# A change to a kernel

A Trainium2 kernel in raw Bass. Each change is traced through the code before it is run; then its result is given, and at the end why.

## The inputs

From the reference program:

~~~python
kernel_name = 'mk_xattn_ffn_d2_seqx_r8_4cc5ed'
~~~

The reference program's inputs, by name, type and shape:

~~~text
x: float32 [32, 128, 128]
ctx_1024: float32 [32, 128, 128]
mask_BxSxS2_ik1: int32 [32, 128, 128]
L0_xattn_Wq: float32 [128, 128]
L0_xattn_Wk: float32 [128, 128]
L0_xattn_Wv: float32 [128, 128]
L0_xattn_Wo: float32 [128, 128]
L0_ffn_W1: float32 [512, 128]
L0_ffn_b1: float32 [512]
L0_ffn_W2: float32 [128, 512]
L0_ffn_b2: float32 [128]
L1_xattn_Wq: float32 [128, 128]
L1_xattn_bq: float32 [128]
L1_xattn_Wk: float32 [32, 128]
L1_xattn_bk: float32 [32]
L1_xattn_Wv: float32 [32, 128]
L1_xattn_bv: float32 [32]
L1_xattn_Wo: float32 [128, 128]
L1_xattn_bo: float32 [128]
L1_xattn_ln_g: float32 [128]
L1_xattn_ln_b: float32 [128]
L1_ffn_wg_red: float32 [16, 128]
L1_ffn_wg: float32 [8, 16]
L1_ffn_w1: float32 [8, 128, 512]
L1_ffn_b1: float32 [8, 512]
L1_ffn_w2: float32 [8, 512, 128]
L1_ffn_b2: float32 [8, 128]
~~~

## The kernel

This version passes the check below. Parts that the changes do not touch are left out, as marked.

~~~python
from contextlib import ExitStack
import numpy as np
import concourse.bass as bass
from concourse import mybir
ALU = mybir.AluOpType
ACT = mybir.ActivationFunctionType
AX = mybir.AxisListType
F32 = mybir.dt.float32
BF16 = mybir.dt.bfloat16
F16 = mybir.dt.float16
I32 = mybir.dt.int32
B, S, D = 32, 128, 128
HEADS, DK = 16, 8
KV1 = 4
FF = 512
FC = FF // 128
EXPERTS, GATE = 8, 16
QUARTERS = 4
HQ = HEADS // QUARTERS
PAIR = 2 * S
# ... lines 21 to 26 left out
TERMS = 96
ROWS = TERMS + 3
VW = DK + 1
VP = 3 * VW
# ... lines 31 to 36 stand in the diff
    with ctx:
        def sb(name, shape, dt=F32):
            return ctx.enter_context(nc.sbuf_tensor(name, shape, dt))
        sems = {}
        def sem(name):
            if name not in sems:
                sems[name] = ctx.enter_context(nc.semaphore(name))
            return sems[name]
        def count(value):
            return max(value, 0) if isinstance(value, int) else value
        bank = [ctx.enter_context(nc.psum_tensor(f"bank{i}", [128, 512], F32)) for i in range(8)]
        SCORE = bank[0:2]
# ... lines 49 to 55 stand in the diff
        negI = sb("negI", [128, 128], BF16)
        upper = sb("upper", [128, 128], BF16)
        cosT = sb("cosT", [128, 128])
# ... lines 59 to 66 left out
        F1 = sb("F1", [128, FF])
        F1b = sb("F1b", [128, FC])
        F2 = sb("F2", [128, FC, 128])
# ... lines 70 to 76 stand in the diff
        ctxT = [sb(f"ctxT{i}", [128, PAIR]) for i in range(2)]
        adj = [sb(f"adj{i}", [128, 2, 128], I32) for i in range(2)]
        mask = sb("mask", [128, BODY, 128], BF16)
# ... lines 80 to 84 left out
        xnT = sb("xnT", [128, 512])
        rotA = [sb(f"rotA{i}", [128, PAIR]) for i in range(2)]
        rotB = [sb(f"rotB{i}", [128, PAIR]) for i in range(2)]
# ... lines 88 to 95 stand in the diff
        negmax = sb("negmax", [128, 2, HEADS])
        negrest = sb("negrest", [128, HEADS])
        negp = sb("negp", [128, 8, HEADS], BF16)
# ... lines 99 to 111 left out
        fxn = sb("fxn", [128, 2, 128])
        fxnT = sb("fxnT", [128, 2, PAIR])
        hT = sb("hT", [128, 2, FC, PAIR])
# ... lines 115 to 137 stand in the diff
            (eye[:], a["eye"]), (W0[:], a["W0"].rearrange("n e m -> e n m")),
            (cosT[:], a["cosT"]), (sinT[:], a["sinT"]),
            (eyeb[:], a["eyeb"]), (negI[:], a["negI"]), (upper[:], a["upper"]),
            (W1Q[:], a["W1Q"]), (W1K[:], a["W1K"]), (W1V[:], a["W1V"]), (W1O[:], a["W1O"]),
            (cols[:, 0:4], a["cols"]),
            (rowsb[:, 0, 0:32], a["bv"].partition_broadcast(128)),
            (rowsb[:, 1, :], a["bo"].partition_broadcast(128)),
            (rowsb[:, 2, :], a["b2"].partition_broadcast(128)),
# ... lines 146 to 152 stand in the diff
        ]
        X_CHUNKS = 4
        LOADED = 16 * len(loads)
# ... lines 156 to 166 left out
        def pair(k):
            return body["i"] * (BODY // 2) + k // 2
        def parity(k):
# ... lines 170 to 175 stand in the diff
        def _(sp):
            for c in range(X_CHUNKS):
                w = B // X_CHUNKS
                sp.dma_start(X[:, c * w:(c + 1) * w, :], xd[:, c * w:(c + 1) * w, :]).then_inc(sem("x_loaded"), 16)
# ... lines 180 to 185 stand in the diff
                    return value if isinstance(value, int) else sp.snap(value)
                def load_ctx(k):
                    p, b = pair(k), parity(k)
                    before, column, row = known(p - 1), known(p * PAIR), known(p * 2)
                    sp.wait_ge(sem(f"v_projected{L}"), count(before))
                    sp.dma_start(ctxT[b][:], ctxd[:, bass.ds(column, PAIR)]).then_inc(sem(f"ctx_loaded{L}{b}"), 16)
                    if L:
                        sp.wait_ge(sem("mask_made"), count(before))
                        sp.dma_start(adj[b][:], maskd[:, bass.ds(row, 2), :]).then_inc(sem(f"adj_loaded{b}"), 16)
# ... lines 195 to 212 left out
                if L == 0:
                    sp.wait_ge(sem("stacks_cleared"), count(4))
# ... lines 215 to 217 left out
                def step(t, j):
                    if j % 2 == 0 and not (isinstance(t, int) and t + 4 >= B):
                        load_ctx(j + 4)
                    if j % 2 == 0 and not (isinstance(t, int) and (t == 0 or t + 2 >= B)):
                        stack(j + 2)
                    if not (isinstance(t, int) and t + 1 >= B):
                        max_rows(t + 1, ((j + 1) // 2) % 2, (j + 1) % 2)
# ... lines 225 to 234 stand in the diff
            def quantize_sums():
                for i in range(2):
                    pe.wait_ge(sem("abs_summed"), count(i + 1))
                    nc.tensor.matmul(MISC[i][:, 0:1], ones[:], qred[:, i:i + 1], start=True, stop=True).then_inc(sem("abs_total"), 1)
                pe.wait_ge(sem("gate_unit"), count(5))
                nc.tensor.transpose(MISC[2][0:GATE, 0:EXPERTS], wgs[:, 1, :], eye[0:EXPERTS, 0:EXPERTS]).then_inc(sem("gate_T"), 1)
# ... lines 241 to 243 left out
            def attention(L):
                n_kv = (HEADS, KV1)[L]
                WQ, WK, WV, WO = ((W0[:, 0, :], W0[:, 2, :], W0[:, 4, :], W0[:, 5, :]) if L == 0 else
                                  (W1Q[:], W1K[:], W1V[:], W1O[:]))
                def xn_transposes(p, first=False):
                    pe.wait_ge(sem(f"xn_ready{L}"), count(2 * (p + 1)))
                    pe.wait_ge(sem(f"k_bank_read{L}" if first else f"v_split{L}"), count(p if first else 3 * (p - 1)))
                    for b in range(2):
                        mm = nc.tensor.transpose(MISC[0][:, b * S:(b + 1) * S], xn[:, b, :], eye[:])
                    mm.then_inc(sem(f"xn_transposed{L}"), 1)
                def project_q(p):
                    pe.wait_ge(sem(f"xnT_ready{L}"), count(p + 1))
                    nc_ = MISC[1]
                    mm = nc.tensor.matmul(nc_[:, 0:PAIR], WQ, xnT[:, 0:PAIR], start=True, stop=True)
                    if L == 0:
                        mm = nc.tensor.matmul(nc_[:, PAIR:2 * PAIR], W0[:, 1, :], xnT[:, 0:PAIR], start=True, stop=True)
                    mm.then_inc(sem(f"q_projected{L}"), 1)
                def project_k(k):
# ... lines 262 to 264 left out
                    mm = nc.tensor.matmul(MISC[2][0:m, 0:PAIR], WK, ctxT[b][:], start=True, stop=True)
                    if L == 0:
                        mm = nc.tensor.matmul(MISC[2][:, PAIR:2 * PAIR], W0[:, 3, :], ctxT[b][:], start=True, stop=True)
                    mm.then_inc(sem(f"k_projected{L}"), 1)
                def project_v(p, b):
                    m = n_kv * DK
                    for h in range(2):
                        mm = nc.tensor.matmul(MISC[0][:, h * 128:h * 128 + m], ctxT[b][:, h * S:(h + 1) * S], WV,
                                              start=True, stop=True)
                    mm.then_inc(sem(f"v_projected{L}"), 1)
                def scores(t, c, pb, tb, mj, k):
# ... lines 276 to 286 left out
                    for i in range(HQ):
                        h = c * HQ + i
                        kv = h if L == 0 else c
                        mm = nc.tensor.matmul(o[:, i * 128:(i + 1) * 128], Qs[pb][0:TERMS, h, tb * S:(tb + 1) * S],
# ... lines 291 to 412 left out
            def ffn():
                def transposes(p, b):
                    pe.wait_ge(sem("f_xn_ready"), count(2 * (p + 1)))
                    pe.wait_ge(sem("f_xnT_ready"), count(p - 1))
                    for h in range(2):
                        mm = nc.tensor.transpose(bank[b][:, h * S:(h + 1) * S], fxn[:, h, :], eye[:])
                    mm.then_inc(sem("f_transposed"), 1)
                def up(p, b):
                    pe.wait_ge(sem("f_xnT_ready"), count(p + 1))
                    for c in range(FC):
                        pe.wait_ge(sem("f_relu"), count(FC * p + c - FC + 1))
                        nc.tensor.matmul(bank[2 + c][:, 0:PAIR], F1[:, c * 128:(c + 1) * 128], fxnT[:, b, :],
                                         start=True, stop=True).then_inc(sem("f_up"), 1)
                def down(p, b):
                    pe.wait_ge(sem("f_relu"), count(FC * (p + 1)))
                    for h in range(2):
                        pe.wait_ge(sem("f_bank_read"), count(2 * p + h - 1))
                        for c in range(FC):
                            mm = nc.tensor.matmul(bank[6 + h][:, 0:128], hT[:, b, c, h * S:(h + 1) * S], F2[:, c, :],
                                                  start=(c == 0), stop=(c == FC - 1))
                        mm.then_inc(sem("f_down"), 1)
                def step(p, b, last):
                    if last < 2:
                        transposes(p + 2, b)
                    if last < 1 or last == 2:
                        pass
                    if not last == 3:
                        up(p + 1, 1 - b)
                    down(p, b)
# ... lines 442 to 446 left out
                with pe.Fori(1, PAIRS // 2 - 1) as i:
                    for b in range(2):
                        step(i * 2 + b, b, 0)
# ... lines 450 to 495 stand in the diff
            def attention(L):
                def evac_xnT(p):
                    act.wait_ge(sem(f"xn_transposed{L}"), count(p + 1))
                    act.wait_ge(sem(f"q_projected{L}"), count(p))
                    nc.scalar.copy(xnT[:, 0:PAIR], MISC[0][:, 0:PAIR]).then_inc(sem(f"xnT_ready{L}"), 1)
# ... lines 501 to 539 left out
                def step(t, j):
                    first = isinstance(t, int) and t == 0
                    for c in range(QUARTERS):
                        exps(t, c)
                    if not first:
                        evac_out(t, j)
                    if j % 2 == 1 and L and not (isinstance(t, int) and t + 3 >= B):
                        biased(j + 3, 0)
                        biased(j + 3, 1)
                    if not (isinstance(t, int) and t + 1 >= B):
                        evac_max(t + 1, (j + 1) % 2, j % 2 == 0)
                    if j % 2 == 0 and not (isinstance(t, int) and t + 4 >= B):
                        evac_xnT(pair(j) + 2)
                body_loop(act, step)
                evac_out(B, 0)
            def ffn():
                def step(p, b):
                    act.wait_ge(sem("f_transposed"), count(p + 1))
                    act.wait_ge(sem("f_up"), count(FC * (p - 1)))
                    nc.scalar.copy(fxnT[:, b, :], bank[b][:, 0:PAIR]).then_inc(sem("f_xnT_ready"), 1)
# ... lines 560 to 571 left out
                with act.Fori(1, PAIRS // 2 - 1) as i:
                    for b in range(2):
# ... lines 574 to 610 stand in the diff
            def attention(L):
                def cut(k, which):
# ... lines 613 to 626 left out
                    nc.gpsimd.tensor_tensor(pc[0:m, 1, :], f, h, ALU.subtract).then_inc(sem(f"{nm}_pieces{L}"), 1)
                    pool.wait_ge(sem(f"{nm}_pieces{L}"), 5 * p + 3)
                    nc.gpsimd.tensor_tensor(r, f, h, ALU.subtract).then_inc(sem(f"{nm}_pieces{L}"), 1)
                    pool.wait_ge(sem(f"{nm}_pieces{L}"), 5 * p + 4)
                    nc.gpsimd.tensor_tensor(pc[0:m, 2, :], r, pc[0:m, 1, :], ALU.subtract).then_inc(sem(f"{nm}_pieces{L}"), 1)
                def low(t, c):
                    pool.wait_ge(sem(f"exp_done{L}"), count(2 * (4 * t + c + 1)))
                    pool.wait_ge(sem(f"pv_done{L}"), count(4 * t + c - 3))
                    nc.gpsimd.tensor_tensor(Pl[:, c, :], P32[:, c, :], Ph[:, c, :], ALU.subtract).then_inc(sem(f"low_even{L}"), 1)
                if L == 0:
# ... lines 637 to 643 stand in the diff
                    cut(2 * p, 1)
                def step(t, j):
                    low(t, 0)
                    if L and not (isinstance(t, int) and t == 0):
                        out_rstd(t)
                    if j % 2 == 0 and not (isinstance(t, int) and t + 4 >= B):
                        rstd_of(f"xn_ready{L}", pair(j) + 2, 2, mv, rstd)
                    if j % 2 == 0 and not (isinstance(t, int) and (t == 0 or t + 2 >= B)):
                        cut(j + 2, 1)
                    low(t, 2)
                    if j % 2 == 1 and not (isinstance(t, int) and t + 3 >= B):
                        cut(j + 3, 0)
                def out_rstd(t):
                    pool.wait_ge(sem("out_norm1"), count(4 * t))
                    pool.wait_ge(sem("out_centred"), count(t - 1))
                    nc.gpsimd.tensor_tensor(orstd[:], omv[:, 1:2], powers[:, 5:6], ALU.add).then_inc(sem("out_rstd"), 1)
# ... lines 660 to 665 left out
            rstd_of("f_xn_ready", 0, 2, mv, rstd)
            with pool.Fori(1, PAIRS) as p:
# ... lines 668 to 674 stand in the diff
                for i in range(n):
                    nc.vector.bn_stats(st_[:, i, :], src(i)).then_inc(sem(name + "_stats"), 1)
                dve.wait_ge(sem(name + "_stats"), index * 2 * n + n)
                dve.sem_inc(sem("stats_seen"), 1)
                for i in range(n):
                    nc.vector.bn_aggr(mv_[:, i, :], st_[:, i, :]).then_inc(sem(name + "_stats"), 1)
            def norm_apply(name, index, n, src, mv_, rs_, dst):
                dve.wait_ge(sem(name + "_rstd"), count(2 * (index + 1)))
                for i in range(n):
# ... lines 684 to 691 stand in the diff
            for i in range(2):
                nc.vector.memset(Ks[i][TERMS:ROWS, :, :], 1.0).then_inc(sem("stacks_cleared"), 1)
# ... lines 694 to 700 stand in the diff
            for i, w in enumerate(FW):
                dve.wait_ge(sem("abs_total"), count(i + 1))
                nc.vector.tensor_scalar(qgam[:, i:i + 1], MISC[i][:, 0:1], 1.0 / (FF * D), 1e-5, ALU.mult, ALU.add).then_inc(sem(f"quant{i}"), 1)
                dve.wait_ge(sem(f"quant{i}"), 1)
                nc.vector.reciprocal(qred[:, i:i + 1], qgam[:, i:i + 1]).then_inc(sem(f"quant{i}"), 1)
                dve.wait_ge(sem(f"quant{i}"), 2)
                nc.vector.tensor_scalar(w, w, qred[:, i:i + 1], 1.0, ALU.mult, ALU.min).then_inc(sem(f"quant{i}"), 1)
                dve.wait_ge(sem(f"quant{i}"), 3)
                nc.vector.tensor_scalar(w, w, -1.0, BIG_ROUND, ALU.max, ALU.add).then_inc(sem(f"quant{i}"), 1)
# ... lines 710 to 724 left out
            def attention(L):
# ... lines 726 to 840 left out
                def step(t, j):
                    first = isinstance(t, int) and t == 0
                    ahead = not (isinstance(t, int) and t + 1 >= B)
# ... lines 844 to 883 left out
            def ffn():
# ... lines 885 to 890 left out
                def add(p):
                    for h in range(2):
                        dve.wait_ge(sem("f_down"), count(2 * p + h + 1))
                        x = X[:, p * 2 + h, :] if isinstance(p, int) else X[:, bass.ds(p * 2 + h, 1), :].rearrange("p o d -> p (o d)")
                        nc.vector.tensor_tensor(tmp[:, h, :], bank[6 + h][:, 0:128], rowsb[:, 2, :], ALU.add).then_inc(sem("f_bank_read"), 1)
                        dve.wait_ge(sem("f_bank_read"), 2 * p + h + 1)
                        nc.vector.tensor_tensor(x, x, tmp[:, h, :], ALU.add).then_inc(sem("f_added"), 1)
# ... lines 898 to 901 left out
                with dve.Fori(0, PAIRS - 3) as p:
                    norm(p + 3)
                    add(p)
# ... lines 905 to 955 stand in the diff
    c, s = np.cos(f).astype(np.float32), np.sin(f).astype(np.float32)
    cosT = np.zeros((DK, HEADS, S), np.float32)
# ... lines 958 to 965 left out
def kernel(**inputs):
# ... lines 967 to 970 left out
    order = by_component(HEADS)
# ... lines 972 to 980 left out
    arrays = {
# ... lines 982 to 987 left out
        "W1Q": g["L1_xattn_Wq"][order].T, "W1K": g["L1_xattn_Wk"][order1].T, "W1V": g["L1_xattn_Wv"].T, "W1O": g["L1_xattn_Wo"].T,
        "cols": cols, "bv": g["L1_xattn_bv"], "bo": g["L1_xattn_bo"], "b2": g["L0_ffn_b2"],
# ... lines 990 to 1004 stand in the diff
~~~

## The check

Each version is built for the chip and then run in the instruction-level simulator with its race detector on. The run must end, and the outputs must be finite and agree with the reference within bounds. A version can fail by a data race, a semaphore race, a deadlock, NaN or inf, wrong values, a read of memory that it has not written, or a refusal by the build. The simulator fills memory that was never written with NaN and refuses most reads of bytes that still belong to an earlier tile. The race detector takes semaphore waits and drains, with what follows from them, as order. Queue order serves between TensorE's matmuls and transposes, except in the row-tile case below; on another engine it does not order a compute instruction's write after an earlier compute instruction's read, whatever the distance. It also counts as data races, when nothing orders them, two engines on one PSUM bank and 32-partition quadrant, reads included; two matmuls from different row tiles of one tiling mode into one bank and quadrant; and two Pool instructions in which different Q7 cores both read or both write the same 16 partitions, the cores being counted from each operand's start partition. A wait on an engine's compute instruction covers its earlier compute instructions. Most reads of SBUF or PSUM bytes last written under another tensor's name are refused, padding included.

## Change 1, to the kernel above

~~~diff
--- before.py
+++ after.py
@@ -31,6 +31,11 @@
 SCALE = float(1.0 / np.sqrt(np.float32(DK)))
 MASKED = -float(2.0 ** 100)
 LN_EPS = 1e-5
+RW = 2 * D + 4
+SCORE_AT, TOKEN_AT = 2 * D, 2 * D + 1
+TOKENS = B * S
+BLOCKS = B + EXPERTS - 1
+TURNS = 3
 BIG_ROUND = 12582912.0
 def build(nc, a, out):
     ctx = ExitStack()
@@ -49,7 +54,8 @@
         SCORET = bank[2:4]
         PVOUT = bank[4]
         MISC = bank[5:8]
-        X = sb("X", [128, B, D])
+        XR = sb("XR", [128, B, RW])
+        X = XR[:, :, D:2 * D]
         eye = sb("eye", [128, 128])
         eyeb = sb("eyeb", [128, 128], BF16)
         ones = sb("ones", [128, 128])
@@ -70,7 +76,6 @@
         WG = sb("WG", [128, GATE])
         wgr = sb("wgr", [EXPERTS, GATE])
         M1 = sb("M1", [128, EXPERTS, FF])
-        M1b = sb("M1b", [128, EXPERTS, FC])
         M2 = sb("M2", [128, EXPERTS, FC, 128])
         M2b = sb("M2b", [128, EXPERTS, 128])
         rank = sb("rank", [128, EXPERTS])
@@ -88,8 +93,8 @@
         full = [sb(f"full{i}", [128, PAIR]) for i in range(2)]
         rest = [sb(f"rest{i}", [128, PAIR]) for i in range(2)]
         piece = [sb(f"piece{i}", [128, 3, PAIR], BF16) for i in range(2)]
-        Qs = [sb(f"Qs{i}", [ROWS, HEADS, PAIR], BF16) for i in range(2)]
-        Ks = [sb(f"Ks{i}", [ROWS, HEADS, PAIR], BF16) for i in range(2)]
+        Qs = [sb(f"Qs{i}", [128, HEADS, PAIR], BF16) for i in range(2)]
+        Ks = [sb(f"Ks{i}", [128, HEADS, PAIR], BF16) for i in range(2)]
         vfull = sb("vfull", [128, 2, 128])
         vrest = sb("vrest", [128, 2, 128])
         Vp = sb("Vp", [128, BODY, HEADS, 3, VW], BF16)
@@ -115,23 +120,46 @@
         tmp = sb("tmp", [128, 2, 128])
         qred = sb("qred", [128, 2])
         qgam = sb("qgam", [128, 2])
-        mxn = sb("mxn", [128, 4, 128])
-        mhT = sb("mhT", [128, 2, FC, 512])
-        my = sb("my", [128, 2, 128])
-        macc = sb("macc", [128, 4, 128])
-        xrT = sb("xrT", [GATE, 512])
+        def carve(tile, *widths):
+            flat = tile[:].rearrange("p h s -> p (h s)").bitcast(F32)
+            ends_ = np.cumsum(widths)
+            assert ends_[-1] <= flat.shape[1]
+            return [flat[:, int(e - w):int(e)] for e, w in zip(ends_, widths)]
+        *bh0, mxT0 = carve(Qs[0], FF, FF, FF, 512)
+        *bh, mxT1 = carve(Qs[1], FF, FF, FF, 512)
+        *bhT, by0 = carve(Ks[0], FF, FF, FF, D)
+        views = carve(Ks[1], *[D] * TURNS, *[RW - D] * TURNS, *[128] * TURNS, *[D] * TURNS)
+        XA, XB, bxT, by = (views[i * TURNS:(i + 1) * TURNS] for i in range(4))
+        mxT = [mxT0, mxT1]
+        xrT = [sb(f"xrT{i}", [GATE, 512]) for i in range(2)]
         wgT = sb("wgT", [GATE, EXPERTS])
         wgn = sb("wgn", [EXPERTS, 3])
         wgs = sb("wgs", [EXPERTS, 2, GATE])
-        lg = sb("lg", [128, 4, EXPERTS])
-        gtmp = sb("gtmp", [128, 4, EXPERTS])
-        gs = sb("gs", [128, 4, 4])
-        wt = sb("wt", [128, 4, EXPERTS])
-        mst = sb("mst", [128, 4, 6])
-        mmv = sb("mmv", [128, 4, 2])
-        mrs = sb("mrs", [128, 4])
+        mst = [sb(f"mst{i}", [128, 4, 6]) for i in range(2)]
+        mmv = [sb(f"mmv{i}", [128, 4, 2]) for i in range(2)]
+        mrs = [sb(f"mrs{i}", [128, 4]) for i in range(2)]
+        lg = sb("lg", [128, B, EXPERTS])
+        ex = sb("ex", [128, B, EXPERTS])
+        cand = sb("cand", [128, B, EXPERTS])
+        chosen = sb("chosen", [128, B, EXPERTS], BF16)
+        top = sb("top", [128, 3, B])
+        cnt = sb("cnt", [128, EXPERTS, B])
+        cum = sb("cum", [128, EXPERTS, B])
+        place = sb("place", [128, 2, EXPERTS * B])
+        zero = sb("zero", [128, EXPERTS * B])
+        ends = sb("ends", [128, 4, EXPERTS + 1])
+        slot = sb("slot", [128, B])
+        sloti = sb("sloti", [128, B], I32)
+        blk = sb("blk", [1, BLOCKS])
+        blkge = sb("blkge", [1, BLOCKS, EXPERTS - 1])
+        expf = sb("expf", [1, BLOCKS])
+        expert = sb("expert", [1, BLOCKS], I32)
+        pad = sb("pad", [128, RW])
+        before = sb("before", [128, 128], BF16)
+        onesb = sb("onesb", [128, 128], BF16)
+        M1b = sb("M1b", [128, EXPERTS, FF])
+        rows_d = nc.dram_tensor("expert_rows", [BLOCKS * 128, RW], F32, kind="Internal").ap()
         xd = a["x"].rearrange("b s d -> s b d")
-        od = out.rearrange("b s d -> s b d")
         maskd = a["mask"].rearrange("b q k -> q b k")
         ctxd = a["ctxT"]
         loads = [
@@ -146,7 +174,8 @@
             (F1[:], a["F1"]), (F1b[:], a["F1b"]), (F2[:], a["F2"].rearrange("(c p) n -> p c n", p=128)),
             (WG[:], a["WG"]), (wgr[:], a["wg"]),
             (rank[:], a["rank"].partition_broadcast(128)),
-            (M1b[:], a["M1b"]),
+            (M1b[:].rearrange("p e n -> p (e n)"), a["M1b"].rearrange("e n -> (e n)").partition_broadcast(128)),
+            (before[:], a["before"]), (blk[:], a["blk"].rearrange("(o n) -> o n", o=1)), (pad[:], a["pad"]),
             (M2b[:], a["M2b"].rearrange("e n -> (e n)").partition_broadcast(128)),
             (M1[:], a["M1"].rearrange("e p n -> p e n")),
             (M2[:], a["M2"].rearrange("e (c p) n -> p e c n", p=128)),
@@ -170,6 +199,14 @@
             return k // 2 % 2
         def turns(k):
             return body["i"] + k // 4 + 1
+        def block_loop(eng, step, first, end):
+            for j in range(first, 2 * TURNS):
+                step(j, j % TURNS, j // TURNS + 1)
+            with eng.Fori(2, BLOCKS // TURNS - 1) as i:
+                for r in range(TURNS):
+                    step(i * TURNS + r, r, i + 1)
+            for j in range(BLOCKS - TURNS, end):
+                step(j, j % TURNS, j // TURNS + 1)
         body["i"] = 0
         block = ctx.enter_context(nc.Block())
         @block.sync
@@ -180,6 +217,9 @@
                 if c == 0:
                     for dst, src in loads:
                         sp.dma_start(dst, src).then_inc(sem("weights_loaded"), 16)
+            sp.wait_ge(sem("weights_loaded"), LOADED)
+            sp.dma_start(rows_d.rearrange("(n p) w -> p n w", p=128), pad[:].unsqueeze(1).broadcast_to([128, BLOCKS, RW])
+                         ).then_inc(sem("rows_blank"), 16)
             def attention(L):
                 n_kv = (HEADS, KV1)[L]
                 def known(value):
@@ -225,10 +265,21 @@
                 body_loop(sp, step)
             attention(0)
             attention(1)
-            for g in range(B // 4):
-                sp.wait_ge(sem("out_ready"), count(g + 1))
-                sp.dma_start(od[:, 4 * g:4 * g + 4, :], X[:, 4 * g:4 * g + 4, :]).then_inc(sem("stored"), 16)
-            sp.wait_ge(sem("stored"), 16 * (B // 4))
+            def load_xn(j, r):
+                ahead = j - TURNS + 1
+                sp.wait_ge(sem("b_transposed"), count(ahead))
+                sp.dma_start(XA[r], rows_d[bass.ds(j * 128, 128), 0:D]).then_inc(sem(f"xa_loaded{r}"), 16)
+            def load_x(j, r, turn):
+                sp.wait_ge(sem(f"gone_out{r}"), count(16 * (turn - 1)))
+                sp.dma_start(XB[r], rows_d[bass.ds(j * 128, 128), D:RW]).then_inc(sem(f"xb_loaded{r}"), 16)
+            sp.wait_ge(sem("scattered"), 16 * B)
+            for j in range(TURNS):
+                load_xn(j, j)
+            def step(j, r, turn):
+                if not isinstance(j, int) or j + TURNS < BLOCKS:
+                    load_xn(j + TURNS, r)
+                load_x(j, r, turn)
+            block_loop(sp, step, 0, BLOCKS)
         @block.tensor
         def _(pe):
             pe.wait_ge(sem("weights_loaded"), LOADED)
@@ -450,46 +501,72 @@
                 step(PAIRS - 2, 0, 2)
                 step(PAIRS - 1, 1, 3)
                 pe.wait_ge(sem("f_bank_read"), count(2 * PAIRS))
-            def moe():
-                for g in range(B // 4):
-                    pe.wait_ge(sem("m_xn_ready"), count(4 * (g + 1)))
-                    pe.wait_ge(sem("m_gated"), count(0))
-                    if g:
-                        pe.wait_ge(sem("m_acc"), count(64 * g))
+            def gate():
+                G = B // 4
+                def transposes(g):
+                    pe.wait_ge(sem("m_xn_ready"), 4 * (g + 1))
+                    pe.wait_ge(sem("m_xT_ready"), count(g - 1))
                     for h in range(4):
-                        mm = nc.tensor.transpose(bank[0][:, h * S:(h + 1) * S], mxn[:, h, :], eye[:])
+                        mm = nc.tensor.transpose(bank[g % 2][:, h * S:(h + 1) * S], XR[:, 4 * g + h, 0:D], eye[:])
                     mm.then_inc(sem("m_transposed"), 1)
-                    pe.wait_ge(sem("m_xnT"), count(g + 1))
-                    nc.tensor.matmul(bank[1][0:GATE, :], WG[:], xnT[:], start=True, stop=True).then_inc(sem("m_red"), 1)
-                    pe.wait_ge(sem("m_redT"), count(g + 1))
+                def reduced(g):
+                    pe.wait_ge(sem("m_xT_ready"), g + 1)
+                    pe.wait_ge(sem("m_reduced_read"), count(g - 1))
+                    nc.tensor.matmul(bank[2 + g % 2][0:GATE, :], WG[:], mxT[g % 2], start=True, stop=True
+                                     ).then_inc(sem("m_reduced"), 1)
+                def logits(g):
+                    pe.wait_ge(sem("m_reduced_read"), g + 1)
+                    pe.wait_ge(sem("m_logits_read"), count(g - 1))
                     for h in range(4):
-                        mm = nc.tensor.matmul(bank[0][:, h * EXPERTS:(h + 1) * EXPERTS], xrT[:, h * S:(h + 1) * S], wgT[:],
-                                              start=True, stop=True)
+                        mm = nc.tensor.matmul(bank[4 + g % 2][:, h * EXPERTS:(h + 1) * EXPERTS],
+                                              xrT[g % 2][:, h * S:(h + 1) * S], wgT[:], start=True, stop=True)
                     mm.then_inc(sem("m_logits"), 1)
-                    def up(e):
-                        n = g * EXPERTS + e
+                for g in range(G + 2):
+                    if g < G:
+                        transposes(g)
+                    if 1 <= g <= G:
+                        reduced(g - 1)
+                    if g >= 2:
+                        logits(g - 2)
+                pe.wait_ge(sem("chosen_ready"), 1)
+                oh = chosen[:].rearrange("p t e -> p (t e)")
+                nc.tensor.matmul(bank[6][:, 0:B * EXPERTS], before[:], oh, start=True, stop=True).then_inc(sem("ranked"), 1)
+                nc.tensor.matmul(bank[7][:, 0:B * EXPERTS], onesb[:], oh, start=True, stop=True).then_inc(sem("ranked"), 1)
+            def experts():
+                def step(j, r, turn):
+                    n1, n2, p1 = (r + 1) % TURNS, (r + 2) % TURNS, (r - 1) % TURNS
+                    if not isinstance(j, int) or j + 2 < BLOCKS:
+                        pe.wait_ge(sem(f"xa_loaded{n2}"), 16 * (turn + (r + 2) // TURNS))
+                        pe.wait_ge(sem("b_xT_ready"), count(j + 2))
+                        nc.tensor.transpose(bank[0][:, 0:128], XA[n2], eye[:]).then_inc(sem("b_transposed"), 1)
+                    if not isinstance(j, int) or 0 <= j + 1 < BLOCKS:
+                        e = pe.value_load(expert[0:1, bass.ds(j + 1, 1)], min_val=0, max_val=EXPERTS - 1)
+                        pe.wait_ge(sem("b_xT_ready"), count(j + 2))
+                        pe.wait_ge(sem("b_biased"), count(j - 1))
+                        nc.tensor.matmul(bank[1 + n1][:], bxT[n1], M1[:, bass.ds(e, 1), :].rearrange("p o n -> p (o n)"),
+                                         start=True, stop=True).then_inc(sem("b_up"), 1)
+                    if not isinstance(j, int) or 0 <= j < BLOCKS:
+                        pe.wait_ge(sem("b_gelu"), count(j + 1))
+                        pe.wait_ge(sem("b_hT_ready"), count(j - 2))
                         for c in range(FC):
-                            pe.wait_ge(sem("m_gelu"), count(FC * n + c - 3))
-                            nc.tensor.matmul(bank[2 + c][:], M1[:, e, c * 128:(c + 1) * 128], xnT[:],
-                                             start=True, stop=True).then_inc(sem("m_up"), 1)
-                    def down(e):
-                        n = g * EXPERTS + e
-                        pe.wait_ge(sem("m_gelu"), count(FC * (n + 1)))
-                        for h in range(4):
-                            pe.wait_ge(sem("m_bank_read"), count(4 * n + h - 1))
-                            for c in range(FC):
-                                mm = nc.tensor.matmul(bank[6 + h % 2][:, 0:128], mhT[:, e % 2, c, h * S:(h + 1) * S],
-                                                      M2[:, e, c, :], start=(c == 0), stop=(c == FC - 1))
-                            mm.then_inc(sem("m_down"), 1)
-                    up(0)
-                    for e in range(EXPERTS):
-                        if e + 1 < EXPERTS:
-                            up(e + 1)
-                        down(e)
+                            mm = nc.tensor.transpose(bank[4 + r][:, c * 128:(c + 1) * 128], bh[r][:, c * 128:(c + 1) * 128], eye[:])
+                        mm.then_inc(sem("b_h_transposed"), 1)
+                    if not isinstance(j, int) or 0 <= j - 1 < BLOCKS:
+                        e = pe.value_load(expert[0:1, bass.ds(j - 1, 1)], min_val=0, max_val=EXPERTS - 1)
+                        pe.wait_ge(sem("b_hT_ready"), count(j))
+                        pe.wait_ge(sem("b_y_read"), count(j - 1))
+                        for c in range(FC):
+                            mm = nc.tensor.matmul(bank[7][:, 0:D], bhT[p1][:, c * 128:(c + 1) * 128],
+                                                  M2[:, bass.ds(e, 1), c, :].rearrange("p o n -> p (o n)"),
+                                                  start=(c == 0), stop=(c == FC - 1))
+                        mm.then_inc(sem("b_down"), 1)
+                pe.wait_ge(sem("expert_ready"), 1)
+                block_loop(pe, step, -2, BLOCKS + 1)
             attention(0)
             ffn()
             attention(1)
-            moe()
+            gate()
+            experts()
         @block.scalar
         def _(act):
             act.wait_ge(sem("weights_loaded"), LOADED)
@@ -574,37 +651,52 @@
                         step(i * 2 + b + 2, b)
                         relus(i * 2 + b + 1, 1 - b)
                 relus(PAIRS - 1, 1)
-            def moe():
-                for g in range(B // 4):
-                    act.wait_ge(sem("m_transposed"), count(g + 1))
-                    act.wait_ge(sem("m_up"), count(FC * EXPERTS * g))
-                    nc.scalar.copy(xnT[:], bank[0][:]).then_inc(sem("m_xnT"), 1)
-                    act.wait_ge(sem("m_red"), count(g + 1))
-                    nc.scalar.copy(xrT[:], bank[1][0:GATE, :]).then_inc(sem("m_redT"), 1)
-                    act.wait_ge(sem("m_maxed"), count(g + 1))
-                    for h in range(4):
-                        nc.scalar.activation(gtmp[:, h, :], lg[:, h, :], ACT.Exp, bias=gs[:, h, 0:1],
-                                             accum_out=gs[:, h, 1:2]).then_inc(sem("m_exp"), 1)
-                    for e in range(EXPERTS):
-                        n = g * EXPERTS + e
-                        for c in range(FC):
-                            act.wait_ge(sem("m_up"), count(FC * n + c + 1))
-                            act.wait_ge(sem("m_down"), count(4 * (n - 1)))
-                            nc.scalar.activation(mhT[:, e % 2, c, :], bank[2 + c][:], ACT.Gelu, bias=M1b[:, e, c:c + 1]
-                                                 ).then_inc(sem("m_gelu"), 1)
+            def gate():
+                G = B // 4
+                for g in range(G + 1):
+                    if g < G:
+                        act.wait_ge(sem("m_transposed"), g + 1)
+                        act.wait_ge(sem("m_reduced"), count(g - 1))
+                        nc.scalar.copy(mxT[g % 2], bank[g % 2][:]).then_inc(sem("m_xT_ready"), 1)
+                    if g >= 1:
+                        act.wait_ge(sem("m_reduced"), g)
+                        act.wait_ge(sem("m_logits"), count(g - 2))
+                        nc.scalar.copy(xrT[(g - 1) % 2][:], bank[2 + (g - 1) % 2][0:GATE, :]).then_inc(sem("m_reduced_read"), 1)
+                act.wait_ge(sem("logits_centred"), 1)
+                nc.scalar.activation(ex[:], lg[:], ACT.Exp).then_inc(sem("gate_exp"), 1)
+            def experts():
+                def step(j, r, turn):
+                    n1, n2 = (r + 1) % TURNS, (r + 2) % TURNS
+                    if not isinstance(j, int) or j + 2 < BLOCKS:
+                        act.wait_ge(sem("b_transposed"), count(j + 3))
+                        act.wait_ge(sem("b_up"), count(j))
+                        nc.scalar.copy(bxT[n2], bank[0][:, 0:128]).then_inc(sem("b_xT_ready"), 1)
+                    if not isinstance(j, int) or 0 <= j + 1 < BLOCKS:
+                        act.wait_ge(sem("b_biased"), count(j + 2))
+                        act.wait_ge(sem("b_h_transposed"), count(j - 1))
+                        nc.scalar.activation(bh[n1], bh0[n1], ACT.Gelu).then_inc(sem("b_gelu"), 1)
+                    if not isinstance(j, int) or 0 <= j < BLOCKS:
+                        act.wait_ge(sem("b_h_transposed"), count(j + 1))
+                        act.wait_ge(sem("b_down"), count(j - 2))
+                        nc.scalar.copy(bhT[r], bank[4 + r][:]).then_inc(sem("b_hT_ready"), 1)
+                block_loop(act, step, -2, BLOCKS)
             attention(0)
             ffn()
             attention(1)
-            moe()
+            gate()
+            experts()
         @block.gpsimd
         def _(pool):
             nc.gpsimd.memset(powers[:, 0:4], -0.5).then_inc(sem("powers_set"), 1)
             nc.gpsimd.memset(powers[:, 4:5], 0.5).then_inc(sem("powers_set"), 1)
             nc.gpsimd.memset(powers[:, 5:9], LN_EPS).then_inc(sem("powers_set"), 1)
             pool.wait_ge(sem("powers_set"), 3)
+            pool.wait_ge(sem("tails_cleared"), 1)
+            nc.gpsimd.iota(XR[:].bitcast(I32)[:, :, TOKEN_AT:TOKEN_AT + 1].rearrange("p t o -> p (t o)"), pattern=[[S, B]], base=0,
+                           channel_multiplier=1).then_inc(sem("tokens_numbered"), 1)
             def rstd_of(name, index, n, mv_, rs_):
                 pool.wait_ge(sem(name + "_stats"), count(2 * n * (index + 1)))
-                pool.wait_ge(sem(name), count(n * index))
+                pool.wait_ge(sem(name), count(n * (index if n == 2 else index - 1)))
                 nc.gpsimd.tensor_tensor(rs_[:], mv_[:, :, 1:2].rearrange("p n o -> p (n o)"), powers[:, 5:5 + n], ALU.add).then_inc(sem(name + "_rstd"), 1)
                 pool.wait_ge(sem(name + "_rstd"), 2 * index + 1)
                 nc.gpsimd.tensor_tensor(rs_[:], rs_[:], powers[:, 0:n], ALU.pow).then_inc(sem(name + "_rstd"), 1)
@@ -637,7 +729,7 @@
                     pool.wait_ge(sem("gate_unit"), count(2))
                     nc.gpsimd.tensor_tensor(wgn[:, 1:2], wgn[:, 0:1], powers[0:EXPERTS, 4:5], ALU.pow).then_inc(sem("gate_norm"), 1)
                     for i in range(2):
-                        nc.gpsimd.memset(Qs[i][:], 0.0).then_inc(sem("stacks_cleared"), 1)
+                        nc.gpsimd.memset(Qs[i][0:ROWS], 0.0).then_inc(sem("stacks_cleared"), 1)
                 for p in range(2):
                     rstd_of(f"xn_ready{L}", p, 2, mv, rstd)
                     cut(2 * p, 0)
@@ -668,7 +760,21 @@
                 rstd_of("f_xn_ready", p, 2, mv, rstd)
             attention(1)
             for g in range(B // 4):
-                rstd_of("m_xn_ready", g, 4, mmv, mrs)
+                rstd_of("m_xn_ready", g, 4, mmv[g % 2], mrs[g % 2])
+            pool.wait_ge(sem("rows_blank"), 16)
+            pool.wait_ge(sem("slots_ready"), 1)
+            pool.wait_ge(sem("tokens_numbered"), 1)
+            for t in range(B):
+                nc.gpsimd.indirect_dma_start(out=rows_d, out_offset=bass.IndirectOffsetOnAxis(ap=sloti[:, t:t + 1], axis=0),
+                                             in_=XR[:, t, :], in_offset=None).then_inc(sem("scattered"), 16)
+            def step(j, r, turn):
+                pool.wait_ge(sem("b_y_ready"), count(j + 1))
+                at_ = XB[r].bitcast(I32)[:, TOKEN_AT - D:TOKEN_AT - D + 1]
+                nc.gpsimd.indirect_dma_start(out=out, out_offset=bass.IndirectOffsetOnAxis(ap=at_, axis=0),
+                                             in_=by[r], in_offset=None).then_inc(sem(f"gone_out{r}"), 16)
+            block_loop(pool, step, 0, BLOCKS)
+            for r in range(TURNS):
+                pool.wait_ge(sem(f"gone_out{r}"), 16 * (BLOCKS // TURNS))
         @block.vector
         def _(dve):
             def norm_stats(name, index, n, src, st_, mv_):
@@ -684,8 +790,12 @@
                     nc.vector.tensor_scalar(dst(i), src(i), mv_[:, i, 0:1], rs_[:, i:i + 1], ALU.subtract, ALU.mult
                                             ).then_inc(sem(name), 1)
             for i in range(2):
-                nc.vector.memset(Ks[i][:], 0.0).then_inc(sem("k_cleared"), 1)
+                nc.vector.memset(Ks[i][0:ROWS], 0.0).then_inc(sem("k_cleared"), 1)
             nc.vector.memset(ones[:], 1.0).then_inc(sem("ones_set"), 1)
+            nc.vector.memset(onesb[:], 1.0).then_inc(sem("ones_set"), 1)
+            nc.vector.memset(zero[:], 0.0).then_inc(sem("ones_set"), 1)
+            nc.vector.memset(ends[:], 0.0).then_inc(sem("ones_set"), 1)
+            nc.vector.memset(XR[:, :, SCORE_AT:RW], 0.0).then_inc(sem("tails_cleared"), 1)
             nc.vector.memset(Vp[:], 0.0).then_inc(sem("v_cleared"), 1)
             nc.vector.memset(negp[:], 0.0).then_inc(sem("ones_set"), 1)
             dve.wait_ge(sem("k_cleared"), 2)
@@ -694,7 +804,7 @@
             dve.wait_ge(sem("v_cleared"), 1)
             nc.vector.memset(Vp[:, :, :, 0, DK:VW], 1.0).then_inc(sem("v_cleared"), 1)
             dve.wait_ge(sem("weights_loaded"), LOADED)
-            dve.wait_ge(sem("ones_set"), 2)
+            dve.wait_ge(sem("ones_set"), 5)
             FW = (F1[:], F2[:].rearrange("p c n -> p (c n)"))
             for i, w in enumerate(FW):
                 nc.vector.tensor_reduce(qred[:, i:i + 1], w, AX.X, ALU.add, apply_absolute_value=True).then_inc(sem("abs_summed"), 1)
@@ -905,51 +1015,108 @@
                 for p in range(PAIRS - 3, PAIRS):
                     add(p)
                 dve.wait_ge(sem("f_added"), 2 * PAIRS)
-            def moe():
+            def gate():
+                G = B // 4
                 dve.wait_ge(sem("attn_added1"), 2 * B)
-                for g in range(B // 4):
-                    dve.wait_ge(sem("m_transposed"), count(g))
-                    norm_stats("m_xn_ready", g, 4, lambda i: X[:, 4 * g + i, :], mst, mmv)
-                    norm_apply("m_xn_ready", g, 4, lambda i: X[:, 4 * g + i, :], mmv, mrs, lambda i: mxn[:, i, :])
-                    dve.wait_ge(sem("m_logits"), count(g + 1))
-                    nc.vector.tensor_copy(lg[:], bank[0][:, 0:4 * EXPERTS].rearrange("p (h e) -> p h e", h=4)).then_inc(sem("m_gate"), 1)
-                    dve.wait_ge(sem("m_gate"), 8 * g + 1)
-                    nc.vector.tensor_reduce(gs[:, :, 0:1], lg[:], AX.X, ALU.max, negate=True).then_inc(sem("m_maxed"), 1)
-                    dve.wait_ge(sem("m_maxed"), count(g + 1))
-                    dve.wait_ge(sem("m_exp"), count(4 * (g + 1)))
-                    nc.vector.reciprocal(gs[:, :, 2:3], gs[:, :, 1:2]).then_inc(sem("m_gate"), 1)
-                    dve.wait_ge(sem("m_gate"), 8 * g + 2)
-                    nc.vector.tensor_scalar(gs[:, :, 3:4], gs[:, :, 0:1], -1.0, None, ALU.mult).then_inc(sem("m_gate"), 1)
-                    dve.wait_ge(sem("m_gate"), 8 * g + 3)
-                    nc.vector.tensor_tensor(wt[:], lg[:], gs[:, :, 3:4].broadcast_to([128, 4, EXPERTS]), ALU.is_ge).then_inc(sem("m_gate"), 1)
-                    dve.wait_ge(sem("m_gate"), 8 * g + 4)
-                    nc.vector.tensor_tensor(wt[:], wt[:], rank[:].unsqueeze(1).broadcast_to([128, 4, EXPERTS]), ALU.mult).then_inc(sem("m_gate"), 1)
-                    dve.wait_ge(sem("m_gate"), 8 * g + 5)
-                    nc.vector.tensor_reduce(gs[:, :, 3:4], wt[:], AX.X, ALU.max).then_inc(sem("m_gate"), 1)
-                    dve.wait_ge(sem("m_gate"), 8 * g + 6)
-                    nc.vector.tensor_tensor(wt[:], rank[:].unsqueeze(1).broadcast_to([128, 4, EXPERTS]),
-                                                   gs[:, :, 3:4].broadcast_to([128, 4, EXPERTS]), ALU.is_equal).then_inc(sem("m_gate"), 1)
-                    dve.wait_ge(sem("m_gate"), 8 * g + 7)
-                    nc.vector.tensor_tensor(wt[:], wt[:], gs[:, :, 2:3].broadcast_to([128, 4, EXPERTS]), ALU.mult).then_inc(sem("m_gate"), 1)
-                    dve.wait_ge(sem("m_gate"), 8 * (g + 1))
-                    for e in range(EXPERTS):
-                        for h in range(4):
-                            n = (g * EXPERTS + e) * 4 + h
-                            dve.wait_ge(sem("m_down"), count(n + 1))
-                            nc.vector.tensor_tensor(my[:, h % 2, :], bank[6 + h % 2][:, 0:128], M2b[:, e, :], ALU.add).then_inc(sem("m_bank_read"), 1)
-                            dve.wait_ge(sem("m_bank_read"), n + 1)
-                            dve.wait_ge(sem("m_acc"), count(2 * (n - 3) - 64 * 0 if n >= 4 else 0))
-                            if e == 0:
-                                nc.vector.tensor_scalar(macc[:, h, :], my[:, h % 2, :], wt[:, h, e:e + 1], None, ALU.mult).then_inc(sem("m_acc"), 2)
-                            else:
-                                nc.vector.scalar_tensor_tensor(macc[:, h, :], my[:, h % 2, :], wt[:, h, e:e + 1], macc[:, h, :],
-                                                               ALU.mult, ALU.add).then_inc(sem("m_acc"), 2)
-                    dve.wait_ge(sem("m_acc"), 64 * (g + 1))
-                    nc.vector.tensor_tensor(X[:, 4 * g:4 * g + 4, :], X[:, 4 * g:4 * g + 4, :], macc[:], ALU.add).then_inc(sem("out_ready"), 1)
+                for g in range(G + 3):
+                    if g < G:
+                        norm_stats("m_xn_ready", g, 4, lambda i: X[:, 4 * g + i, :], mst[g % 2], mmv[g % 2])
+                    if 1 <= g <= G:
+                        norm_apply("m_xn_ready", g - 1, 4, lambda i: X[:, 4 * (g - 1) + i, :], mmv[(g - 1) % 2], mrs[(g - 1) % 2],
+                                   lambda i: XR[:, 4 * (g - 1) + i, 0:D])
+                    if g >= 3:
+                        k = g - 3
+                        dve.wait_ge(sem("m_logits"), k + 1)
+                        nc.vector.tensor_copy(lg[:, 4 * k:4 * k + 4, :], bank[4 + k % 2][:, 0:4 * EXPERTS].rearrange("p (h e) -> p h e", h=4)
+                                              ).then_inc(sem("m_logits_read"), 1)
+                dve.wait_ge(sem("m_logits_read"), G)
+                per = [128, B, EXPERTS]
+                ranks = rank[:].unsqueeze(1).broadcast_to(per)
+                def col(i):
+                    return top[:, i, :].unsqueeze(2).broadcast_to(per)
+                nc.vector.tensor_reduce(top[:, 0, :], lg[:], AX.X, ALU.max, negate=True).then_inc(sem("choosing"), 1)
+                dve.wait_ge(sem("choosing"), 1)
+                nc.vector.tensor_tensor(lg[:], lg[:], col(0), ALU.add).then_inc(sem("logits_centred"), 1)
+                dve.wait_ge(sem("logits_centred"), 1)
+                nc.vector.scalar_tensor_tensor(cand[:], lg[:], 0.0, ranks, ALU.is_ge, ALU.mult).then_inc(sem("choosing"), 1)
+                dve.wait_ge(sem("choosing"), 2)
+                nc.vector.tensor_reduce(top[:, 1, :], cand[:], AX.X, ALU.max).then_inc(sem("choosing"), 1)
+                dve.wait_ge(sem("choosing"), 3)
+                nc.vector.tensor_tensor(chosen[:], ranks, col(1), ALU.is_equal).then_inc(sem("chosen_ready"), 1)
+                dve.wait_ge(sem("gate_exp"), 1)
+                nc.vector.tensor_reduce(top[:, 2, :], ex[:], AX.X, ALU.add).then_inc(sem("choosing"), 1)
+                dve.wait_ge(sem("choosing"), 4)
+                dve.wait_ge(sem("tokens_numbered"), 1)
+                nc.vector.reciprocal(XR[:, :, SCORE_AT], top[:, 2, :]).then_inc(sem("choosing"), 1)
+                dve.wait_ge(sem("ranked"), 2)
+                nc.vector.tensor_copy(cnt[:], bank[7][:, 0:B * EXPERTS].rearrange("p (t e) -> p e t", e=EXPERTS)).then_inc(sem("placing"), 1)
+                dve.wait_ge(sem("placing"), 1)
+                cumf, cntf = cum[:].rearrange("p e t -> p (e t)"), cnt[:].rearrange("p e t -> p (e t)")
+                nc.vector.tensor_tensor_scan(cumf, cntf, zero[:], 0.0, ALU.add, ALU.add).then_inc(sem("placing"), 1)
+                dve.wait_ge(sem("placing"), 2)
+                nc.vector.tensor_copy(ends[:, 0, 1:EXPERTS + 1], cum[:, :, B - 1]).then_inc(sem("placing"), 1)
+                nc.vector.tensor_tensor(place[:, 0, :], cumf, cntf, ALU.subtract).then_inc(sem("placing"), 1)
+                dve.wait_ge(sem("placing"), 4)
+                n = ends[:, 1, 0:EXPERTS]
+                nc.vector.tensor_tensor(n, ends[:, 0, 1:EXPERTS + 1], ends[:, 0, 0:EXPERTS], ALU.subtract).then_inc(sem("placing"), 1)
+                dve.wait_ge(sem("placing"), 5)
+                nc.vector.tensor_scalar(n, n, 63.5, 1.0 / 128, ALU.add, ALU.mult).then_inc(sem("placing"), 1)
+                dve.wait_ge(sem("placing"), 6)
+                nc.vector.tensor_scalar(n, n, BIG_ROUND, None, ALU.add).then_inc(sem("placing"), 1)
+                dve.wait_ge(sem("placing"), 7)
+                nc.vector.tensor_scalar(n, n, BIG_ROUND, None, ALU.subtract).then_inc(sem("placing"), 1)
+                dve.wait_ge(sem("placing"), 8)
+                nc.vector.tensor_tensor_scan(ends[:, 2, 1:EXPERTS + 1], n, zero[:, 0:EXPERTS], 0.0, ALU.add, ALU.add).then_inc(sem("placing"), 1)
+                dve.wait_ge(sem("placing"), 9)
+                nc.vector.scalar_tensor_tensor(ends[:, 3, 0:EXPERTS], ends[:, 2, 0:EXPERTS], 128.0, ends[:, 0, 0:EXPERTS],
+                                               ALU.mult, ALU.subtract).then_inc(sem("placing"), 1)
+                nc.vector.tensor_tensor(blkge[:], blk[:].unsqueeze(2).broadcast_to([1, BLOCKS, EXPERTS - 1]),
+                                        ends[0:1, 2, 1:EXPERTS].unsqueeze(1).broadcast_to([1, BLOCKS, EXPERTS - 1]),
+                                        ALU.is_ge).then_inc(sem("placing"), 1)
+                dve.wait_ge(sem("placing"), 11)
+                nc.vector.tensor_reduce(expf[:], blkge[:], AX.X, ALU.add).then_inc(sem("placing"), 1)
+                p0 = place[:, 0, :].rearrange("p (e t) -> p e t", t=B)
+                p1 = place[:, 1, :].rearrange("p (e t) -> p e t", t=B)
+                nc.vector.tensor_tensor(p1, p0, ends[:, 3, 0:EXPERTS].unsqueeze(2).broadcast_to([128, EXPERTS, B]), ALU.add
+                                        ).then_inc(sem("placing"), 1)
+                dve.wait_ge(sem("placing"), 13)
+                nc.vector.tensor_copy(expert[:], expf[:]).then_inc(sem("expert_ready"), 1)
+                nc.vector.tensor_tensor(cand[:], bank[6][:, 0:B * EXPERTS].rearrange("p (t e) -> p t e", e=EXPERTS),
+                                        p1.rearrange("p e t -> p t e"), ALU.add).then_inc(sem("placing"), 1)
+                dve.wait_ge(sem("placing"), 14)
+                nc.vector.tensor_tensor(cand[:], cand[:], chosen[:], ALU.mult).then_inc(sem("placing"), 1)
+                dve.wait_ge(sem("placing"), 15)
+                nc.vector.tensor_reduce(slot[:], cand[:], AX.X, ALU.add).then_inc(sem("placing"), 1)
+                dve.wait_ge(sem("placing"), 16)
+                nc.vector.tensor_copy(sloti[:], slot[:]).then_inc(sem("slots_ready"), 1)
+            def experts():
+                def step(j, r, turn):
+                    n1, p1 = (r + 1) % TURNS, (r - 1) % TURNS
+                    if not isinstance(j, int) or 0 <= j + 1 < BLOCKS:
+                        e = dve.value_load(expert[0:1, bass.ds(j + 1, 1)], min_val=0, max_val=EXPERTS - 1)
+                        dve.wait_ge(sem("b_up"), count(j + 2))
+                        dve.wait_ge(sem("b_gelu"), count(j - 1))
+                        nc.vector.tensor_tensor(bh0[n1], bank[1 + n1][:], M1b[:, bass.ds(e, 1), :].rearrange("p o n -> p (o n)"), ALU.add
+                                                ).then_inc(sem("b_biased"), 1)
+                    if not isinstance(j, int) or 0 <= j - 1 < BLOCKS:
+                        e = dve.value_load(expert[0:1, bass.ds(j - 1, 1)], min_val=0, max_val=EXPERTS - 1)
+                        prior = turn - 1 if r == 0 else turn
+                        dve.wait_ge(sem("b_down"), count(j))
+                        dve.wait_ge(sem("b_y_ready"), count(j - 1))
+                        nc.vector.tensor_tensor(by0, bank[7][:, 0:D], M2b[:, bass.ds(e, 1), :].rearrange("p o n -> p (o n)"), ALU.add
+                                                ).then_inc(sem("b_y_read"), 1)
+                        dve.wait_ge(sem("b_y_read"), count(j))
+                        dve.wait_ge(sem(f"xb_loaded{p1}"), 16 * prior)
+                        dve.wait_ge(sem(f"gone_out{p1}"), count(16 * (prior - 1)))
+                        nc.vector.scalar_tensor_tensor(by[p1], by0, XB[p1][:, SCORE_AT - D:SCORE_AT - D + 1], XB[p1][:, 0:D],
+                                                       ALU.mult, ALU.add).then_inc(sem("b_y_ready"), 1)
+                dve.wait_ge(sem("expert_ready"), 1)
+                block_loop(dve, step, -1, BLOCKS + 1)
             attention(0)
             ffn()
             attention(1)
-            moe()
+            gate()
+            experts()
 def rope_tables():
     inv = (1.0 / np.power(np.float32(10000.0), np.arange(0, DK, 2, dtype=np.float32) / np.float32(DK))).astype(np.float32)
     f = np.outer(np.arange(S, dtype=np.float32), inv).astype(np.float32)
@@ -990,15 +1157,20 @@
         "F1": g["L0_ffn_W1"].T, "F1b": g["L0_ffn_b1"].reshape(FC, 128).T, "F2": g["L0_ffn_W2"].T,
         "WG": g["L1_ffn_wg_red"].T, "wg": g["L1_ffn_wg"],
         "rank": (EXPERTS - np.arange(EXPERTS)).astype(np.float32),
-        "M1": g["L1_ffn_w1"], "M1b": g["L1_ffn_b1"].reshape(EXPERTS, FC, 128).transpose(2, 0, 1), "M2": g["L1_ffn_w2"], "M2b": g["L1_ffn_b2"],
+        "M1": g["L1_ffn_w1"], "M1b": g["L1_ffn_b1"], "M2": g["L1_ffn_w2"], "M2b": g["L1_ffn_b2"],
     }
+    padrow = np.zeros((128, RW), np.float32)
+    padrow[:, TOKEN_AT] = (TOKENS + np.arange(128, dtype=np.int32)).view(np.float32)
+    arrays["pad"] = padrow
+    arrays["before"] = np.triu(np.ones((128, 128)), 1).astype(ml_dtypes.bfloat16)
+    arrays["blk"] = np.arange(BLOCKS, dtype=np.float32)
     nc = bacc.Bacc("TRN2", target_bir_lowering=False, num_devices=1)
     feeds, aps = {}, {}
     for name, v in arrays.items():
         v = np.ascontiguousarray(v)
         feeds[f"in_{name}"] = v
         aps[name] = nc.dram_tensor(f"in_{name}", v.shape, mybir.dt.from_np(v.dtype), kind="ExternalInput").ap()
-    out = nc.dram_tensor("out_0", (B, S, D), F32, kind="ExternalOutput").ap()
+    out = nc.dram_tensor("out_0", (TOKENS + 128, D), F32, kind="ExternalOutput").ap()
     build(nc, aps, out)
     r = run_bass_kernel_spmd(nc, [feeds], core_ids=[0])
-    return r.results[0]["out_0"]
+    return r.results[0]["out_0"][0:TOKENS].reshape(B, S, D)
~~~

### Trace

1. The hunks, in order.
- Constants: RW = 260, SCORE_AT = 256, TOKEN_AT = 257, BLOCKS = 39, TURNS = 3.
- `X` becomes a view of columns 128:256 of `XR` [128, 32, 260].
- `M1b` grows to [128, 8, 512]; `Qs` and `Ks` grow to 128 partitions.
- `carve` makes fp32 views of `Qs` and `Ks`; new routing tensors; DRAM `rows_d`.
- New loads: `M1b`, `before`, `blk`, `pad`.
- `block_loop`; SP blanks `rows_d` (`rows_blank`).
- SP's stores give way to `load_xn` and `load_x`.
- PE, ScalarE: `moe` becomes `gate` and `experts`, banks 0 to 7.
- Pool: `iota`, a changed wait in `rstd_of`, memset of `0:ROWS`, indirect scatters.
- VectorE: new memsets, `ones_set` 5, `gate`, `experts`.
- Host: `pad`, `before`, `blk`, an output of 4224 rows.

2. Space. Added bytes per partition: `XR` 33280 − 16384 = 16896; `M1b` 16384 − 128 = 16256; `xrT` 2048; routing tensors and `pad` about 11 KiB. Removed: `mxn` 2048, `mhT` 16384, `my` 1024, `macc` 2048. Net growth is near 24 KiB. Several allocations are left out, so the total cannot be formed. A carved tile holds 16 × 256 × 2 bytes = 2048 words. `Qs`: 3 × 512 + 512 = 2048; `Ks[0]`: 1664; `Ks[1]`: 384 + 396 + 384 + 384 = 1548. All fit.

3. First writers. `XR[:, :, 0:D]` is written by `norm_apply`, the tail by the memset, `iota` and the reciprocal. Each carved view keeps the name of its tile and is written on all 128 partitions before a read: `mxT`, `bxT`, `bhT` by ScalarE copies, `bh0`, `by0`, `by` by VectorE, `bh` by Gelu, `XA`, `XB` by DMA. `ends[:, 0, 0]` and `ends[:, 2, 0]` come from the memset. VectorE increments `ones_set` for `ones`, `onesb`, `zero`, `ends`, `negp`: 5, as waited.

4. Does `mxT` overwrite `Qs` while attention still reads it? The copy waits `m_transposed`, which follows `m_xn_ready`, which follows `attn_added1` ≥ 64; the PE transposes also stand behind the score matmuls in queue order. The write is ordered.

5. Gate buffers, G = 8. `transposes(g)` waits `m_xT_ready` ≥ g − 1, the copy out of the same bank at g − 2. The copy into `mxT[g % 2]` waits `m_reduced` ≥ g − 1, covering `reduced(g − 2)`. `reduced` and `logits` wait in the same way on `m_reduced_read` and `m_logits_read`. `rstd_of` with n = 4 waits `m_xn_ready` ≥ 4(g − 1), so the apply of g − 2 has read `mrs[g % 2]`.

6. Is VectorE's own reuse of `mst` and `mmv` ordered, now that the `m_transposed` wait is gone? `bn_stats(g)` rewrites `mst[g % 2]`, read by `bn_aggr(g − 2)`. In trip g − 1, `norm_apply(g − 2)` waited `_rstd`, whose Pool instruction waited `_stats` ≥ 8(g − 1), those aggregates. `bn_aggr(g)` rewrites `mmv[g % 2]`, read by `norm_apply(g − 2)`. It waits `_stats` ≥ 8g + 4, the `bn_stats(g)` instructions, issued after that apply, and a wait covers earlier instructions of the engine. Both hold. No cycle appears: the `lg` copy for k = g − 3 needs only applies already issued.

7. Routing arithmetic. Blocks per expert are round((n + 63.5)/128): n = 0 gives 0.496 → 0, n = 1 gives 0.504 → 1, n = 128 gives 1.496 → 1, n = 129 → 2. The slot is the rank within the sequence (bank 6), plus `cum − cnt`, minus the expert's start, plus 128 × its first block. With 4096 tokens and 8 experts the blocks number at most 39. `expf` counts cumulative ends ≤ block, at most 7. The `placing` counts run 1, 2, 4, 5 to 9, 11, 13, 14 to 16, matching each wait. The rewrite of `cand` follows many later waits on VectorE.

8. Is the score column ordered before the scatter? The reciprocal precedes `tensor_copy(sloti…)`, and Pool waits `slots_ready`, which covers it. `rows_blank` ≥ 16 orders the blanking. SP waits `scattered` ≥ 512, the full count of 32 DMAs. Slots are unique.

9. Expert pipeline, where count j + 1 means block j is done.
- PE step j transposes block j + 2 into bank 0 after `b_xT_ready` ≥ j + 2, the copy of j + 1. For j = −2: r = 1, turn = 0, n2 = 0, wait 16 × (0 + 1) = 16. For j = 7: r = 1, turn 3, `xa_loaded0` ≥ 64, the fourth load (block 9).
- `up(j + 1)` waits `b_biased` ≥ j − 1, releasing bank 1 + n1 from block j − 2.
- Bank 4 + r waits `b_hT_ready` ≥ j − 2; bank 7 waits `b_y_read` ≥ j − 1.
- SP `step(0)` calls `load_xn(3, 0)`, ahead = 1: block 0 transposed.
- `load_x` waits `gone_out{r}`, the last reader of `XB[r]`.
- `by0` waits `b_y_ready` ≥ j − 1; at j = 39, r = 0, prior = 13, `xb_loaded2` ≥ 208, the thirteenth load.
- `Fori(2, 12)` covers j = 6 to 35, the tail starts at 36.
First uses of banks 1 to 7 follow `expert_ready` or `scattered`: bank 6, read after `expert_ready` is raised, is first written for block 2, behind `slots_ready`. Every wait is reachable.

10. Padding rows. `padrow[:, TOKEN_AT]` holds 4096 + p for partition p, and the blanking copies it to every block. An unfilled row p of any block therefore scatters to output row 4096 + p. Within one DMA the indices are unique, as the Trainium skill's page "DMA: Bandwidth & Descriptors" demands. Across blocks they repeat: at least 39 × 128 − 4096 = 896 padded rows land on 128 destinations.

11. Are those writes ordered? Pool's step waits only `b_y_ready` ≥ j + 1. That instruction waited `gone_out{p1}` for block j − 3 alone. Through SP, `load_x(j)` also waits for block j − 3 only. So the scatters of blocks j − 1 and j − 2 may be in flight with that of block j. The same page states that nothing orders two DMAs except the first one's completion semaphore, even on one queue.

12. Do neighbouring blocks share a padded row? With U = sum of ceil(n_e/128) blocks used, blocks U to 38 are wholly padding. If U ≤ 37, blocks 37 and 38 both write rows 4096 to 4223. If U = 38, block 37 ends an expert's run and shares row 4223 with block 38 unless it is exactly full. Only U = 39 avoids this, and it needs seven blocks' worth of padding in the partial blocks, about 112 rows of 128 each. For ordinary routing U is near 36, so two unordered writes to the same DRAM bytes occur, though the rows are discarded on the host.

13. Weighing. Counts, banks, first writers and slot arithmetic close on printed lines. SBUF space is unresolved, and the Trainium skill does not say how `value_load` or a register-indexed matmul operand is checked. The one fault shown by the code is the write-after-write on output rows 4096 and up, between scatters of adjacent blocks with no semaphore between them. The forecast is a data race on `out`, with a pass as the next likeliest result.

Verdict before the run: it fails with a data race (chance of passing: 42 in 100).

### Result

The version failed with a data race.

~~~text
RaceCondition: Single-core race (core 0)
WRITE(out_0) without proper synchronization with prior op WRITE(out_0) that updates gone_out1 to 112, but this WRITE only waited on gone_out1 >= 96. Both are SDMA packets (numbered per (queue, engine) ring, over the whole run, in the order their producers registered them): prior is packet #51 on SWDGE queue 0 (qPoolDynamic) engine 8; current is packet #53 on SWDGE queue 0 (qPoolDynamic) engine 8: same ring (engine 8), but no packet from #51 up to (not including) #53 carries DMB or WB, and a bit on the later packet itself orders nothing before it. Remedy: DMB or WB on the earlier packet (or one [cut]
Prior Instruction I-6606 :  PL DMACopy out=[dt.float32@out_0_set:[[128, 4224], [1, 128]]] in=[dt.float32@Ks1_set+1292:[[2048, 128], [1, 128]], dt.int32@Ks1_set+645:[[2048, 128], [1, 1]], R[Pool_last_index_6604]] queue=qPoolDynamic mode=Copy oob_is_err=True cce_op=AluOpType.bypass single_packet=False ant_dge_precooked=False  update:S[gone_out1]+=16
Current Instruction I-6600 :  PL DMACopy out=[dt.float32@out_0_set:[[128, 4224], [1, 128]]] in=[dt.float32@Ks1_set+1164:[[2048, 128], [1, 128]], dt.int32@Ks1_set+513:[[2048, 128], [1, 1]], R[Pool_last_index_6598]] queue=qPoolDynamic mode=Copy oob_is_err=True cce_op=AluOpType.bypass single_packet=False ant_dge_precooked=False  update:S[gone_out0]+=16
~~~

## Trying a fix

Step 11 found it. I-6606 is the scatter of block 19 (gone_out1 to 112); current I-6600 on gone_out0 is block 21, ordered only behind block 16 (gone_out1 >= 96). Both write padded rows of out_0. The repair has to order each scatter behind the previous one, and Pool issues them all.

~~~diff
--- before.py
+++ after.py
@@ -770,4 +770,5 @@
             def step(j, r, turn):
                 pool.wait_ge(sem("b_y_ready"), count(j + 1))
+                pool.wait_ge(sem(f"gone_out{(r - 1) % TURNS}"), count(16 * (turn - 1 if r == 0 else turn)))
                 at_ = XB[r].bitcast(I32)[:, TOKEN_AT - D:TOKEN_AT - D + 1]
                 nc.gpsimd.indirect_dma_start(out=out, out_offset=bass.IndirectOffsetOnAxis(ap=at_, axis=0),
~~~

Block 21 now waits gone_out2 >= 112 (block 20), whose scatter waited gone_out1 >= 112 (block 19), so no two scatters overlap. For r = 0 the count is 16 * (turn - 1), zero at block 0; for r = 1 and 2 it is 16 * turn. Each counted scatter is issued earlier by Pool, so no cycle arises, and no space is added. What remains is a later fault hidden by this one, or wrong values. Chance of passing: 84 in 100.

The patched version passed the check.

The run confirms that chaining Pool's scatters ends the race and that no second fault was hidden; the patched version was not run on a chip. The patch cures the fault, but gives up all overlap between scatters. Unique padding destinations, through `padrow` and the size of `out_0`, are another place to mend. "ordered only behind block 16" is false: block 21 also follows block 18, through `gone_out0`; block 16 is its latest on `gone_out1`.

## Why change 1 failed

The Trainium skill's page "DMA: Bandwidth & Descriptors" gives the rule: a shared queue and engine do not order two DMAs' writes; the completion semaphore does. Unique indices within each scatter do not help across scatters. Before the change, each store to `od` wrote a slice of its own, so none needed a wait on its neighbour.

Only the checker objects: the contested rows are cut off by `[0:TOKENS]`.

The trace in hindsight. Steps 10 and 11 decided it, and both hold: repeated padding destinations, and no wait on the two blocks before.

Step 12 is false in "Only U = 39 avoids this": U = 38 with block 37 full also avoids the tail pair, and any two partly filled blocks within two of each other share row 4223 whatever U is. The reported pair is of that kind, not 37 and 38. It lies two blocks apart, so step 13 is too narrow in "between scatters of adjacent blocks"; step 11 had named both distances. "U is near 36" was a guess.

Step 2's "about 11 KiB" recounts to 12600 bytes, which puts its net growth near 25 KiB, not 24. Step 4 rested on left-out attention lines. The failing run reached block 21, so the build had accepted the space, `value_load` and the register-indexed operands; the patched version then passed with all of them unchanged.

To carry over. When several indirect scatters are in flight and padding rows go to dummy destinations, check that those destinations are unique across all DMAs not separated by a completion wait, not merely within one DMA. Test partly filled blocks in mid-run as well as the empty ones at the end.
